# A change to a kernel

A Trainium2 kernel in Tile for eight cores. Each change is traced through the code before it is run; then its result is given, and at the end why.

## The inputs

From the reference program:

~~~python
kernel_name = 'mk_xattn_ffn_d1_seqx_r2_95a615'
~~~

The reference program's inputs, by name, type and shape, before any split over the cores:

~~~text
x: bfloat16 [1, 4096, 512]
ctx_1024: bfloat16 [1, 3202, 512]
L0_xattn_Wq: bfloat16 [512, 512]
L0_xattn_bq: bfloat16 [512]
L0_xattn_Wk: bfloat16 [512, 512]
L0_xattn_bk: bfloat16 [512]
L0_xattn_Wv: bfloat16 [512, 512]
L0_xattn_bv: bfloat16 [512]
L0_xattn_Wo: bfloat16 [512, 512]
L0_xattn_bo: bfloat16 [512]
L0_ffn_W_enc: bfloat16 [512, 1024]
L0_ffn_b_enc: bfloat16 [1024]
L0_ffn_W_s2c: bfloat16 [1024, 64]
L0_ffn_b_s2c: bfloat16 [64]
L0_ffn_Wr: bfloat16 [64, 8]
L0_ffn_br: bfloat16 [8]
L0_ffn_W1: bfloat16 [8, 64, 512]
L0_ffn_b1: bfloat16 [8, 512]
L0_ffn_W2: bfloat16 [8, 512, 64]
L0_ffn_b2: bfloat16 [8, 64]
L0_ffn_W_c2s: bfloat16 [64, 1024]
L0_ffn_b_c2s: bfloat16 [1024]
L0_ffn_W_dec: bfloat16 [1024, 512]
L0_ffn_b_dec: bfloat16 [512]
L0_ffn_ln_g: bfloat16 [512]
L0_ffn_ln_b: bfloat16 [512]
~~~

## The kernel

This version passes the check below.

~~~python
from concourse import mybir, bass
from concourse.masks import make_identity
BF = mybir.dt.bfloat16
F32 = mybir.dt.float32
ALU = mybir.AluOpType
ACTF = mybir.ActivationFunctionType
AX = mybir.AxisListType
SCALE = 32.0 ** -0.5
EPS = 1e-5
SH0, SH1, SH2 = 25.0, 38.0, 52.0
def input_shard_spec():
    return {}
def kernel(tc, ins, outs):
    nc = tc.nc
    out = outs[0]
    x, ctx = ins["x"], ins["ctx_1024"]
    W = {k.split("_", 2)[2]: ins[k] for k in ins if k.startswith("L0_")}
    with (
        tc.sbuf_pool(name="cst", bufs=1) as cst,
        tc.sbuf_pool(name="wk", bufs=2) as wk,
        tc.sbuf_pool(name="wf", bufs=2) as wf,
        tc.sbuf_pool(name="big", bufs=3) as big,
        tc.sbuf_pool(name="pp", bufs=4) as pp,
        tc.psum_pool(name="pS", bufs=3) as pS,
        tc.psum_pool(name="pX", bufs=1) as pX,
        tc.psum_pool(name="pO", bufs=1) as pO,
    ):
        build(tc, nc, out, x, ctx, W, cst, wk, wf, big, pp, pS, pX, pO)
def build(tc, nc, out, x, ctx, W, cst, wk, wf, big, pp, pS, pX, pO):
    V, A, G, T = nc.vector, nc.scalar, nc.gpsimd, nc.tensor
    MT = mybir.EngineType
    def mk(name, shape, dt=BF):
        return cst.tile(shape, dt, name=name)
    ident = mk("ident", [128, 128])
    wn = {}
    WT = {n: mk(f"{n}T", [128, 4, 512]) for n in ("Wk", "Wq", "Wv", "Wo")}
    def load_w(n, eng):
        wn[n] = big.tile([128, 4, 512], BF, name=f"{n}n", tag="big")
        eng.dma_start(out=wn[n][:], in_=W[n].rearrange("(m p) i -> p m i", p=128))
    man = tc.manual_schedule(engines={MT.PE, MT.Activation, MT.DVE, MT.Pool, MT.SP})
    man.__enter__()
    load_w("Wk", nc.scalar)
    pid = nc.sync.partition_id()
    xt = [mk(f"xt{t}", [128, 512]) for t in range(4)]
    ct = [mk(f"ct{t}", [128, 512]) for t in range(4)]
    def load_x(t):
        for b2 in range(2):
            nc.sync.dma_start(out=xt[t][64 * b2:64 * b2 + 64, :], in_=x[0, bass.ds(1024 * t + 512 * b2 + 64 * pid, 64), :])
    def load_c(t):
        if t < 3:
            nc.sync.dma_start(out=ct[t][:], in_=ctx[0, bass.ds(1024 * t + 128 * pid, 128), :])
        else:
            nc.sync.dma_start(out=ct[3][0:16, :], in_=ctx[0, bass.ds(3072 + 16 * pid, 16), :])
            nc.sync.dma_start(out=ct[3][16:18, :], in_=ctx[0, 3200:3202, :])
    def row1(ap):
        return ap.rearrange("(o n) -> o n", o=1)
    def bcast(t_, ap, n):
        nc.sync.dma_start(out=t_[:], in_=row1(ap[:]).broadcast_to([128, n]))
    load_x(0)
    load_c(0)
    e0 = mk("e0", [128, 512])
    V.memset(e0[:], 0.0)
    wrm = pX.tile([128, 512], F32, name="wrm", tag="XY")
    def warm(n):
        for _ in range(n):
            T.matmul(wrm[:], lhsT=e0[:, 128:256], rhs=e0[:], start=True, stop=True)
    one1 = mk("one1", [128, 1])
    V.memset(one1[:], 1.0)
    one1e = mk("one1e", [128, 1])
    A.activation(one1e[:], one1[:], ACTF.Exp, bias=-1.0)
    load_w("Wq", nc.scalar)
    ident_build(nc, ident)
    brow = {}
    for n in ("bk", "bq"):
        brow[n] = wf.tile([1, 512], BF, name=n + "r", tag="xn2" if n == "bk" else "xT2")
        nc.sync.dma_start(out=brow[n][:], in_=row1(W[n][:]))
    load_w("Wv", nc.sync)
    bvb = mk("bvb", [128, 512])
    bcast(bvb, W["bv"], 512)
    load_c(1)
    load_x(1)
    ones = mk("ones", [128, 32])
    V.memset(ones[:], 1.0)
    ones25 = mk("ones25", [128, 32])
    V.memset(ones25[:], 0.0)
    V.memset(ones25[0:2, :], 1.0)
    nhalf = mk("nhalf", [128, 1], F32)
    V.memset(nhalf[:], -0.5)
    stat = mk("stat", [128, 4], F32)
    msk = mk("msk", [128, 2, 64])
    G.memset(msk[:], 1.0)
    G.affine_select(msk[:].rearrange("p a (R i) -> p a R i", R=2), msk[:].rearrange("p a (R i) -> p a R i", R=2),
                    pattern=[[32, 2], [64, 2], [1, 32]], compare_op=ALU.is_ge, fill=0.0, base=0, channel_multiplier=-1)
    wenc = mk("wenc", [128, 4, 1024])
    ws2c = mk("ws2c", [128, 8, 64])
    w1a = mk("w1a", [65, 8, 512])
    w2 = mk("w2", [128, 32, 64])
    wc2s = mk("wc2s", [65, 1024])
    wdec = mk("wdec", [128, 8, 512])
    wra = mk("wra", [65, 8])
    bs2c = mk("bs2c", [64, 1])
    bs2cf = mk("bs2cf", [64, 1], F32)
    bob, gb, lbb = mk("bob", [128, 512]), mk("gb", [128, 512]), mk("lbb", [128, 512])
    rows = {n: mk(n, [128, ln]) for n, ln in (("benc", 1024), ("b2r", 512), ("bdec", 512))}
    gate_t = mk("gate_t", [128, 8])
    def late_loads():
        for t_ in rows.values():
            G.memset(t_[:], 0.0)
        sy = nc.sync
        load_w("Wo", sy)
        sy.dma_start(out=wenc[:], in_=W["W_enc"].rearrange("(k p) n -> p k n", p=128))
        load_c(2)
        load_x(2)
        sy.dma_start(out=rows["benc"][0:1, :], in_=row1(W["b_enc"][:]))
        sy.dma_start(out=ws2c[:], in_=W["W_s2c"].rearrange("(k p) n -> p k n", p=128))
        sy.dma_start(out=bs2c[:], in_=W["b_s2c"][:].rearrange("(n o) -> n o", o=1), allow_slow_non_contiguous=True)
        bcast(bob, W["bo"], 512)
        sy.dma_start(out=wra[0:64], in_=W["Wr"][:, :])
        sy.dma_start(out=wra[64:65], in_=row1(W["br"][:]))
        sy.dma_start(out=w1a[0:64], in_=W["W1"].rearrange("e m n -> m e n"))
        sy.dma_start(out=w1a[64:65], in_=W["b1"].rearrange("(o e) n -> o e n", o=1))
        sy.dma_start(out=w2[:], in_=W["W2"].rearrange("e (k p) n -> p (e k) n", p=128))
        sy.dma_start(out=rows["b2r"][0:1, :], in_=row1(W["b2"].rearrange("e m -> (e m)")))
        sy.dma_start(out=wc2s[0:64], in_=W["W_c2s"][:, :])
        sy.dma_start(out=wc2s[64:65], in_=row1(W["b_c2s"][:]))
        sy.dma_start(out=wdec[:], in_=W["W_dec"].rearrange("(k p) n -> p k n", p=128))
        sy.dma_start(out=rows["bdec"][0:1, :], in_=row1(W["b_dec"][:]))
        bcast(gb, W["ln_g"], 512)
        bcast(lbb, W["ln_b"], 512)
        load_x(3)
        load_c(3)
    evc = [0]
    def wtrans(n, eng=None):
        if n == "Wo":
            wop = big.tile([128, 4, 512], BF, name="wop", tag="big")
            for m in range(4):
                for h in range(2):
                    G.tensor_copy(wop[:, m, :].rearrange("p (a R c h) -> p h R a c", a=4, R=8, h=2)[:, h],
                                  wn[n][:, m, :].rearrange("p (R h a c) -> p h R a c", R=8, a=4, h=2)[:, h])
            yield 0.0, 0.0, 5.0, 0.35
        for k in range(4):
            if n == "Wo":
                ps = pO.tile([128, 512], BF, name="ps_wt", tag="o")
            else:
                ps = pS.tile([128, 512], BF, name="ps_wt", tag="S")
            for m in range(4):
                src = wop if n == "Wo" else wn[n]
                T.transpose(ps[:, 128 * m:128 * m + 128], src[:, m, 128 * k:128 * k + 128], ident[:])
            o, i = WT[n][:, k, :], ps[:]
            if n in ("Wq", "Wk"):
                o = o.rearrange("p (m S c) -> p S m c", m=4, S=8)
                i = i.rearrange("p (S m c) -> p S m c", m=4, S=8)
            if n != "Wo" and k % 2:
                A.activation(o, i, ACTF.Copy)
            else:
                V.tensor_copy(o, i)
            yield 0.35, 0.6, 0.0, 0.35
    bT = {n: mk(n + "T", [128, 4], F32) for n in ("bk", "bq")}
    def bias_t(n):
        bp = wf.tile([1, 512], BF, name=n + "p", tag="yg" if n == "bk" else "on")
        V.tensor_copy(bp[:].rearrange("p (m S c) -> p S m c", m=4, S=8), brow[n][:].rearrange("p (S m c) -> p S m c", m=4, S=8))
        ps = pO.tile([128, 4], F32, name="ps_b", tag="o")
        for m in range(4):
            T.matmul(ps[:, m:m + 1], lhsT=bp[:, 128 * m:128 * m + 128], rhs=one1[0:1, 0:1], start=(m == 0), stop=(m == 3), skip_group_check=True)
        V.tensor_copy(bT[n][:], ps[:])
    QT = [mk(f"QT{t}", [128, 2, 8, 32]) for t in range(4)]
    KT = [mk(f"KT{t}", [128, 8, 128 if t < 3 else 18]) for t in range(4)]
    VT = [mk(f"VT{t}", [128, 8, 64]) for t in range(3)] + [mk("VT3", [128, 64])]
    V25r = mk("V25r", [2, 8, 64])
    KT25 = mk("KT25", [128, 128])
    KT24 = mk("KT24", [128, 8, 16])
    V25 = mk("V25", [128, 64])
    V.memset(KT25[:], 0.0)
    V.memset(V25[:], 0.0)
    OR = [mk(f"OR{t}", [128, 4, 128]) for t in range(4)]
    LR = [mk(f"LR{t}", [128, 4, 128], F32) for t in range(4)]
    GT = [nc.dram_tensor(f"GT{t}", [8, 128, 512], BF) for t in range(3)] + [mk("GT3", [128, 8, 512])]
    shared = [t_[:] for t_ in (*QT, *KT, *VT, V25r, *OR, *LR, GT[3])] + [GT[t][:, :, :] for t in range(3)]
    def ln_stats(src, nm):
        st = wk.tile([128, 6], F32, name="st", tag="st")
        V.bn_stats(st[:], src)
        mv = wk.tile([128, 2], F32, name="mv", tag="mv" + nm)
        V.bn_aggr(mv[:], st[:])
        ve = wk.tile([128, 1], F32, name="ve", tag="ve")
        V.tensor_scalar(ve[:], mv[:, 1:2], EPS, None, ALU.add)
        rs = wk.tile([128, 1], F32, name="rs", tag="rs" + nm)
        G.tensor_tensor(rs[:], ve[:], nhalf[:], ALU.pow)
        return mv, rs
    win = [False]
    late = [False]
    def transp(src, n, dst, pool, tag):
        if win[0] or late[0]:
            pool, tag = pS, "S"
        ps = pool.tile([128, 4, 128], BF, name="ps_t", tag=tag)
        for k in range(4):
            T.transpose(ps[:, k, 0:n], src[0:n, 128 * k:128 * k + 128], ident[0:n, 0:n])
        V.tensor_copy(dst[:, :, 0:n], ps[:, :, 0:n])
    with tc.collective(replica_groups=[list(range(8))], shared_outs=shared, sems=16) as cc:
        sem_i = [0]
        def exchange(items):
            sem = cc.sems[sem_i[0]]
            sem_i[0] += 1
            tot = 0
            for o, i, pat, kind in items:
                sz = {"sizes": {"a": 4, "c": 8}} if "(a c) (S f)" in pat else {}
                tot += cc.remote_dma_broadcast_einops(o, i, remote_sem=sem, **{kind: pat}, **sz)
            cc.wait_inc(sem, tot, acquire=[it[0] for it in items])
        PQ = "R (S c) a f -> S (a c) R f"
        class Qkv:
            def __init__(self, t):
                self.t, self.nk = t, (128 if t < 3 else 18)
                self.early = t == 0
            def ps(self, shape, dt, nm):
                if self.early:
                    return pS.tile(shape, dt, name=nm, tag="S")
                return pO.tile(shape, dt, name=nm, tag="o")
            def c_t(self):
                self.cT = wk.tile([128, 4, 128], BF, name="cT", tag="cT")
                transp(ct[self.t], self.nk, self.cT, pO, "o")
            def k_mm(self):
                nk = self.nk
                self.ks = wk.tile([128, 4, 128], BF, name="ks", tag="ks")
                ps = self.ps([128, 4, 128], F32, "ps_k")
                for m in range(4):
                    for k in range(4):
                        T.matmul(ps[:, m, 0:nk], lhsT=WT["Wk"][:, k, 128 * m:128 * m + 128], rhs=self.cT[:, k, 0:nk],
                                 start=(m == 0 and k == 0), stop=(m == 3 and k == 3), skip_group_check=True)
                    if m == 1:
                        yield 0.5, None, 0.0, 0.5
                V.tensor_tensor(self.ks[:, :, 0:nk], ps[:, :, 0:nk], bT["bk"][:].unsqueeze(2).broadcast_to([128, 4, nk]), ALU.add)
            def ln(self):
                t = self.t
                mv, rs = ln_stats(xt[t][:], "q")
                self.xn = wk.tile([128, 512], BF, name="xn", tag="xn")
                V.tensor_scalar(self.xn[:], xt[t][:], mv[:, 0:1], rs[:], ALU.subtract, ALU.mult)
            def x_t(self):
                self.xT = wk.tile([128, 4, 128], BF, name="xT", tag="xT")
                transp(self.xn, 128, self.xT, pO, "o")
            def q_mm(self):
                self.qs = wk.tile([128, 4, 128], BF, name="qs", tag="qs")
                ps = self.ps([128, 4, 128], F32, "ps_q")
                for m in range(4):
                    for k in range(4):
                        T.matmul(ps[:, m, :], lhsT=WT["Wq"][:, k, 128 * m:128 * m + 128], rhs=self.xT[:, k, :],
                                 start=(m == 0 and k == 0), stop=(m == 3 and k == 3), skip_group_check=True)
                    if m == 1:
                        yield 0.5, None, 0.0, 0.5
                V.tensor_tensor(self.qs[:], ps[:], bT["bq"][:].unsqueeze(2).broadcast_to([128, 4, 128]), ALU.add)
            def v_mm(self):
                nk = self.nk
                self.vs = wk.tile([128, 512], BF, name="vs", tag="vs")
                ps = self.ps([128, 512], F32, "ps_v")
                for k in range(4):
                    T.matmul(ps[0:nk, :], lhsT=self.cT[:, k, 0:nk], rhs=WT["Wv"][:, k, :], start=(k == 0), stop=(k == 3))
                    if k == 1:
                        yield 0.5, None, 0.0, 0.5
                V.tensor_tensor(self.vs[0:nk, :], ps[0:nk, :], bvb[0:nk, :], ALU.add)
            def q_items(self):
                t = self.t
                return [(QT[t][64 * par:64 * par + 64, b], self.qs[:, :, 64 * b + 32 * par:64 * b + 32 * par + 32], PQ, "rearrange")
                        for b in range(2) for par in range(2)]
            def k_items(self):
                t = self.t
                return [(KT[t][64 * par:64 * par + 64], self.ks[:, :, 0:self.nk], PQ, "rearrange") for par in range(2)]
            def v_items(self):
                t = self.t
                if t < 3:
                    return [(VT[t][:], self.vs[:], "R p (S f) -> S p R f", "rearrange")]
                return [(VT[3][:], self.vs[0:16, :], "R p (S f) -> S (R p) f", "rearrange"),
                        (V25r[:], self.vs[16:18, :], "R p (S f) -> S p R f", "rearrange")]
            def steps(self, early=False):
                if not early:
                    self.c_t()
                    self.ln()
                    yield 0.3, 0.6, 0.7, 0.5
                yield from self.k_mm()
                yield 0.5, 0.9, 1.0, "w", 0.3
                self.x_t()
                yield 0.3, 0.6, 0.7, 0.5
                yield from self.q_mm()
                yield 0.5, 0.9, 0.3, 0.5
                yield from self.v_mm()
                exchange(self.k_items() + self.q_items() + self.v_items())
                yield 0.5, 0.9, 0.3, 0.3
        def klhs(j, v):
            p = slice(32 * v, 32 * v + 32)
            if j == 25:
                return KT25[p, :]
            if j == 24:
                return KT24[p].rearrange("p R k -> p (R k)")
            return KT[j // 8][p, j % 8, :]
        def vlhs(j, h):
            f = slice(32 * h, 32 * h + 32)
            if j == 25:
                return V25[:, f]
            if j == 24:
                return VT[3][:, f]
            return VT[j // 8][:, j % 8, f]
        def prep24():
            V.tensor_copy(KT24[:], KT[3][:, :, 0:16])
            V.tensor_copy(KT25[:, 0:2], KT[3][:, 0, 16:18])
            V.tensor_copy(V25[0:2, :], V25r[:, 0, :])
        def qk_exp(b, chunks):
            t, q0 = b // 2, 256 * (b % 2)
            P = pp.tile([128, 2, 2, 512], BF, name="P", tag="P")
            Qf = QT[t][:].rearrange("p b R i -> p (b R i)")
            S = [pS.tile([128, 2, 512], F32, name=f"S{par}", tag="S") for par in range(2)]
            ncol = chunks[-1][2] + 256 - chunks[-1][1]
            for j, c0, o0, _m in chunks:
                n = 256 - c0
                for par in range(2):
                    for h in range(2):
                        v = 2 * par + h
                        T.matmul(S[par][:, h, o0:o0 + n], lhsT=klhs(j, v), rhs=Qf[32 * v:32 * v + 32, q0 + c0:q0 + 256],
                                 start=True, stop=True, skip_group_check=True)
            for par in range(2):
                if b == 0 and chunks[0][0] == 0:
                    A.activation(P[:, par, :, 0:64], S[par][:, :, 0:64], ACTF.Exp, bias=-SH0, scale=SCALE)
                    A.activation(P[:, par, :, 64:ncol], S[par][:, :, 64:ncol], ACTF.Exp, bias=-SH1, scale=SCALE)
                else:
                    A.activation(P[:, par, :, 0:ncol], S[par][:, :, 0:ncol], ACTF.Exp, bias=-(SH1 if b == 0 else SH2), scale=SCALE)
            for j, c0, o0, m_ in chunks:
                if m_:
                    V.tensor_tensor(P[:, :, :, o0:o0 + 64], P[:, :, :, o0:o0 + 64], msk[:].unsqueeze(2).broadcast_to([128, 2, 2, 64]), ALU.mult)
            return P
        def av(XY, P, chunks, first, last):
            for ci, (j, c0, o0, _m) in enumerate(chunks):
                n = 256 - c0
                st = first and ci == 0
                sp = last and ci == len(chunks) - 1
                on = ones25 if j == 25 else ones
                for q in range(4):
                    h = q % 2
                    T.matmul(XY[32 * q:32 * q + 32, :, c0:256], lhsT=(vlhs(j, h) if q < 2 else on[:]),
                             rhs=P[:, :, h, o0:o0 + n], start=st, stop=sp, skip_group_check=True)
        def groups_of(b):
            groups = []
            nf = min(4 * b, 24)
            for j in range(0, nf, 2):
                groups.append([(j, 0, 0, False), (j + 1, 0, 256, False)])
            if b < 6:
                groups.append([(4 * b, 0, 0, True), (4 * b + 1, 64, 256, True), (4 * b + 3, 192, 448, True)])
                groups.append([(4 * b + 2, 128, 0, True)])
            elif b == 6:
                groups.append([(24, 0, 0, True), (25, 64, 256, True)])
            else:
                groups.append([(24, 0, 0, False), (25, 0, 256, False)])
            return groups
        bufs = {}
        def evac(b, XY):
            t, b2 = b // 2, b % 2
            if b2 == 0:
                bufs[t] = (wk.tile([64, 8, 2, 2, 32], BF, name="os", tag="os"), wk.tile([128, 8, 2, 2, 32], F32, name="ls", tag="ls"))
            os_, ls_ = bufs[t]
            V.tensor_copy(os_[:, :, b2], XY[0:64].rearrange("p a (s i) -> p s a i", s=8))
            if b == 7:
                A.activation(ls_[64:128, :, b2], XY[64:128].rearrange("p a (s i) -> p s a i", s=8), ACTF.Copy)
            else:
                V.tensor_copy(ls_[64:128, :, b2], XY[64:128].rearrange("p a (s i) -> p s a i", s=8))
            if b2 == 1:
                PO = "R (a c) (S f) -> S (R c) a f"
                items = [(OR[t][h:128:2], os_[32 * h:32 * h + 32].rearrange("p s b a i -> p (s b a i)"), PO, "rearrange") for h in range(2)]
                items += [(LR[t][h:128:2], ls_[64 + 32 * h:96 + 32 * h].rearrange("p s b a i -> p (s b a i)"), PO, "rearrange") for h in range(2)]
                exchange(items)
        def ffn(t):
            pcnt = [0]
            def ps1(shape, dt, nm):
                if late[0] or win[0]:
                    return pS.tile(shape, dt, name=nm, tag="S")
                return pO.tile(shape, dt, name=nm, tag="o")
            xb = wf.tile([128, 512], F32, name="xb", tag="xb")
            G.tensor_tensor(xb[:], xt[t][:], bob[:], ALU.add)
            rl = wf.tile([128, 128], F32, name="rl", tag="rl")
            on = wf.tile([128, 4, 128], BF, name="on", tag="on")
            V.reciprocal(rl[:], LR[t][:, 0])
            V.tensor_tensor(on[:], OR[t][:], rl[:].unsqueeze(1).broadcast_to([128, 4, 128]), ALU.mult)
            yield 0.0, 0.0, 2.2, 0.55
            ps = ps1([128, 512], F32, "ps_o")
            for k in range(4):
                T.matmul(ps[:], lhsT=on[:, k, :], rhs=WT["Wo"][:, k, :], start=(k == 0), stop=(k == 3))
                if k == 1:
                    yield 0.55, None, 0.0, 0.55
            x1 = wf.tile([128, 512], F32, name="x1", tag="x1")
            V.tensor_tensor(x1[:], ps[:], xb[:], ALU.add)
            mv, rs = ln_stats(x1[:], "f")
            xn = wf.tile([128, 512], BF, name="xn2", tag="xn2")
            V.tensor_scalar(xn[:], x1[:], mv[:, 0:1], rs[:], ALU.subtract, ALU.mult)
            G.tensor_tensor(x1[:], x1[:], lbb[:], ALU.add)
            jk = wf.tile([128, 128], F32, name="jk", tag="jk")
            V.scalar_tensor_tensor(jk[:], LR[t][:, 0], 1e-5, rl[:],
                                   ALU.mult, ALU.add, accum_out=stat[:, t:t + 1])
            yield 0.55, 1.0, 4.0, "w", 0.3
            xT = wf.tile([128, 4, 128], BF, name="xT2", tag="xT2")
            transp(xn, 128, xT, pO, "o")
            yield 0.3, 0.6, 0.7, 0.45
            def sigm(ps, sg, hf):
                th = wf.tile([128, 4, 128], BF, name="th", tag="th")
                A.activation(th[:], ps[:], ACTF.Tanh, scale=0.5)
                V.tensor_scalar(sg[:, 4 * hf:4 * hf + 4], th[:], 0.5, 0.5, ALU.mult, ALU.add)
            sg = wf.tile([128, 8, 128], BF, name="sge", tag="sge")
            for hf in range(2):
                ps = ps1([128, 4, 128], F32, "ps_e")
                for m4 in range(4):
                    m = 4 * hf + m4
                    for k in range(4):
                        T.matmul(ps[:, m4, :], lhsT=wenc[:, k, 128 * m:128 * m + 128], rhs=xT[:, k, :],
                                 start=(m4 == 0 and k == 0), stop=False, skip_group_check=True)
                    T.matmul(ps[:, m4, :], lhsT=rows["benc"][:, 128 * m:128 * m + 128], rhs=e0[:, 0:128], start=False, stop=(m4 == 3), skip_group_check=True)
                    if m4 < 3:
                        yield 0.38, None, 0.0, 0.4
                sigm(ps, sg, hf)
                if hf:
                    yield 0.38, -1, -1, "w", 0.55
                else:
                    yield 0.38, -1, -1, 0.4
            ps = ps1([64, 128], F32, "ps_s")
            for m in range(8):
                T.matmul(ps[:], lhsT=ws2c[:, m, :], rhs=sg[:, m, :], start=(m == 0), stop=(m == 7))
            ca = wf.tile([65, 128], BF, name="ca", tag="ca")
            V.memset(ca[64:65, :], 1.0)
            V.tensor_scalar(ca[0:64, :], ps[:], bs2cf[:], None, ALU.add)
            yield 0.55, 0.6, 0.8, 0.1
            pr = ps1([128, 8], F32, "ps_r")
            T.matmul(pr[:], lhsT=ca[:], rhs=wra[:], start=True, stop=True)
            lg = wf.tile([128, 8], F32, name="lg", tag="lg")
            V.tensor_copy(lg[:], pr[:])
            hs = big.tile([128, 8, 512], BF, name="hs", tag="big")
            def w1(e):
                ph = ps1([128, 4, 128], F32, "ps_h")
                for m in range(4):
                    T.matmul(ph[:, m, :], lhsT=w1a[:, e, 128 * m:128 * m + 128], rhs=ca[:],
                             start=(m == 0), stop=(m == 3), skip_group_check=True)
                if late[0] and e % 2:
                    A.activation(hs[:, e, :], ph[:].rearrange("p m f -> p (m f)"), ACTF.Relu)
                else:
                    V.tensor_scalar(hs[:, e, :], ph[:].rearrange("p m f -> p (m f)"), 0.0, None, ALU.max)
            m8 = wf.tile([128, 8], F32, name="m8", tag="m8")
            V.max(m8[:], lg[:])
            ex = wf.tile([128, 8], F32, name="ex", tag="ex")
            V.tensor_scalar(ex[:], lg[:], m8[:, 0:1], None, ALU.subtract)
            yield 0.1, 0.5, 0.0, "w", 0.35
            g8 = wf.tile([128, 8], F32, name="g8", tag="g8")
            sm = wf.tile([128, 1], F32, name="sm", tag="sm")
            for e in range(8):
                w1(e)
                if e == 2:
                    A.activation(ex[:], ex[:], ACTF.Exp)
                if e == 4:
                    V.scalar_tensor_tensor(g8[:], lg[:], m8[:, 1:2], ex[:], ALU.is_ge, ALU.mult, accum_out=sm[:])
                    V.reciprocal(sm[:], sm[:])
                    V.tensor_scalar(g8[:], g8[:], sm[:], None, ALU.mult)
                if e < 7:
                    yield 0.35, 0.85, 0.0, "w", 0.35
                else:
                    yield 0.35, 0.85, 0.0, 0.5
            py = ps1([128, 8, 64], F32, "ps_y")
            T.matmul(py[:], lhsT=e0[:, 0:128], rhs=rows["b2r"][:], start=True, stop=False, skip_group_check=True)
            for e in range(8):
                for m in range(4):
                    T.matmul(py[:, e, :], lhsT=hs[:, e, 128 * m:128 * m + 128], rhs=w2[:, 4 * e + m, :],
                             start=False, stop=(e == 7 and m == 3), skip_group_check=True)
                if e in (1, 3, 5):
                    yield 0.45, None, 0.0, 0.45
            yg = wf.tile([128, 8, 64], BF, name="yg", tag="yg")
            V.tensor_tensor(yg[:], py[:], g8[:].unsqueeze(2).broadcast_to([128, 8, 64]), ALU.mult)
            yo = wf.tile([128, 64], BF, name="yo", tag="yo")
            with nc.allow_low_precision("the expert sum is rounded once"):
                V.tensor_reduce(yo[:], yg[:].rearrange("p e m -> p m e"), axis=AX.X, op=ALU.add)
            yield 0.45, 0.9, 2.0, "w", 0.15
            pe_ = ps1([64, 128], BF, "ps_eo")
            T.transpose(pe_[:], yo[:], ident[:])
            ea = wf.tile([65, 128], BF, name="ea", tag="ea")
            V.memset(ea[64:65, :], 1.0)
            V.tensor_copy(ea[0:64, :], pe_[:])
            yield 0.1, 0.5, 0.7, 0.35
            sg = wf.tile([128, 8, 128], BF, name="sgc", tag="sgc")
            for hf in range(2):
                ps = ps1([128, 4, 128], F32, "ps_c")
                for m4 in range(4):
                    m = 4 * hf + m4
                    T.matmul(ps[:, m4, :], lhsT=wc2s[:, 128 * m:128 * m + 128], rhs=ea[:],
                             start=(m4 == 0), stop=(m4 == 3), skip_group_check=True)
                sigm(ps, sg, hf)
                yield 0.35, -1, -1, 0.35 if hf == 0 else 0.5
            pd = ps1([128, 512], F32, "ps_d")
            T.matmul(pd[:], lhsT=e0[:, 0:128], rhs=rows["bdec"][:], start=True, stop=False)
            for m in range(8):
                T.matmul(pd[:], lhsT=sg[:, m, :], rhs=wdec[:, m, :], start=False, stop=(m == 7))
                if m in (0, 2, 4, 6):
                    yield 0.55, None, 0.0, 0.55
            if t < 3:
                dd = wf.tile([128, 512], F32, name="dd", tag="dd")
                V.tensor_copy(dd[:], pd[:])
                pd = dd
            mv, rs = ln_stats(pd[:], "d")
            dg = wf.tile([128, 512], F32, name="dg", tag="dg")
            V.scalar_tensor_tensor(dg[:], pd[:], mv[:, 0:1], gb[:], ALU.subtract, ALU.mult)
            ot = wf.tile([128, 512], BF, name="ot", tag="ot")
            V.scalar_tensor_tensor(ot[:], dg[:], rs[:], x1[:], ALU.mult, ALU.add)
            yield 0.3, 0.95, 3.9, 0.0
            if t < 3:
                exchange([(GT[t][:, :, :], ot[:], "R p f -> S R p f", "repeat")])
            for b2 in range(2):
                r0 = 1024 * t + 512 * b2
                if t < 3:
                    nc.sync.dma_start(out=out[0, r0:r0 + 512, :].rearrange("(R r) f -> R r f", R=8), in_=GT[t][:, 64 * b2:64 * b2 + 64, :])
                else:
                    p = slice(64 * b2, 64 * b2 + 64)
                    exchange([(GT[t][p], ot[p], "R p f -> S p R f", "repeat")])
                    nc.sync.dma_start(out=out[0, r0:r0 + 512, :].rearrange("(R r) f -> r R f", R=8), in_=GT[t][p])
            yield 0.0, 0.0, 0.0
        def run(g):
            for _ in g:
                pass
        q0 = Qkv(0)
        warm(7)
        run(wtrans("Wk"))
        q0.c_t()
        bias_t("bk")
        run(q0.k_mm())
        exchange(q0.k_items())
        q0.ln()
        warm(2)
        run(wtrans("Wq"))
        q0.x_t()
        bias_t("bq")
        run(q0.q_mm())
        exchange(q0.q_items())
        run(wtrans("Wv"))
        run(q0.v_mm())
        exchange(q0.v_items())
        q1 = Qkv(1)
        q1.c_t()
        q1.ln()
        V.tensor_copy(e0[0:1, 0:128], one1[0:1, 0:1].broadcast_to([1, 128]))
        man.__exit__(None, None, None)
        tc.no_sync_barrier()
        late_loads()
        slots = [(b, gi, ch) for b in range(8) for gi, ch in enumerate(groups_of(b))]
        first_slot = {}
        for i, (b, gi, ch) in enumerate(slots):
            if gi == 0:
                first_slot[b] = i
        NS = len(slots)
        jobs = [
            [q1.steps(True), 0, 0.0],
            [wtrans("Wo"), 2, 0.0],
            [Qkv(2).steps(), first_slot[2] + 1, 0.0],
            [ffn(0), first_slot[2] + 3, 0.0, None, None],
            [Qkv(3).steps(), first_slot[4] + 1, 0.0],
            [ffn(1), first_slot[4] + 3, 0.0, None, None],
            [ffn(2), first_slot[6] + 3, 0.0, None, None],
        ]
        for jb in jobs:
            jb.extend([None] * (5 - len(jb)))
            jb.append(0.3)
        jobs[6][4] = jobs[3]
        clk = {"pe": 0.0, "act": 0.0, "bank": 0.0}
        held = [None]
        def step(job):
            r = next(job[0], None)
            if r is None:
                print("job", jobs.index(job), "done", clk)
                job[0] = None
                held[0] = None
                return
            pe, hold, rdy = r[:3]
            job[3] = len(r) > 3 and r[3] == "w"
            job[5] = r[-1] if len(r) > 3 else 0.3
            clk["pe"] += pe
            if win[0]:
                job[2] = clk["pe"] + rdy
                return
            held[0] = job if hold is None else None
            if hold == -1:
                clk["act"] = max(clk["act"], clk["pe"]) + 0.5
                clk["bank"] = clk["act"] + 0.2
                job[2] = clk["act"] + 0.6
            else:
                if hold is not None:
                    clk["bank"] = clk["pe"] + hold
                job[2] = clk["pe"] + rdy
        def live(job, i):
            return job[0] is not None and i >= job[1] and (job[4] is None or job[4][0] is None)
        def side(i, limit, s_free=None):
            while clk["pe"] < limit:
                best = None
                for job in jobs:
                    if live(job, i) and (held[0] is job or held[0] is None):
                        at = max(job[2], clk["pe"], 0.0 if held[0] is job else clk["bank"])
                        if at + job[5] <= limit and (best is None or at < best[0] - 0.25):
                            best = (at, job)
                if best is None:
                    break
                clk["pe"] = best[0]
                step(best[1])
            if s_free is not None and held[0] is None:
                for job in jobs:
                    if live(job, i) and job[3] and job[2] <= max(clk["pe"], s_free):
                        clk["pe"] = max(clk["pe"], s_free)
                        win[0] = True
                        step(job)
                        win[0] = False
                        break
        prev = None
        XYs = {}
        e_prev = (0.0, 0.0)
        man = tc.manual_schedule(engines={MT.PE, MT.Activation})
        man.__enter__()
        for i, (b, gi, ch) in enumerate(slots):
            if b == 6 and gi == 0:
                prep24()
            P = qk_exp(b, ch)
            ncol = ch[-1][2] + 256 - ch[-1][1]
            nqk = sum(256 - c[1] for c in ch)
            clk["pe"] = max(clk["pe"], e_prev[0]) + 0.12 + nqk / 1950.0
            h = 0.06 + 2 * ncol / 1200.0
            s0 = max(clk["act"], clk["pe"])
            clk["act"] = s0 + 2 * h
            e_cur = (s0 + h, s0 + 2 * h)
            side(i, e_prev[1] + 0.3, e_prev[1])
            if prev is not None:
                pb, pgi, pch, pP, pl = prev
                if pgi == 0:
                    XYs[pb] = pX.tile([128, 2, 256], F32, name="XY", tag="XY")
                av(XYs[pb], pP, pch, pgi == 0, pl)
                clk["pe"] = max(clk["pe"], e_prev[1]) + 0.12 + 2 * sum(256 - c[1] for c in pch) / 1950.0
                if pl:
                    evac(pb, XYs[pb])
            e_prev = e_cur
            side(i, e_cur[1] - 0.25)
            last = i + 1 == NS or slots[i + 1][0] != b
            prev = (b, gi, ch, P, last)
            if i == 2:
                V.tensor_copy(bs2cf[:], bs2c[:])
        print("LEFT", [k for k, jb in enumerate(jobs) if jb[0] is not None], clk)
        pb, pgi, pch, pP, pl = prev
        av(XYs[pb], pP, pch, False, True)
        evac(pb, XYs[pb])
        if held[0] is not None:
            while held[0] is not None:
                step(held[0])
        man.__exit__(None, None, None)
        late[0] = True
        g3 = ffn(3)
        rest = [jb[0] for jb in jobs if jb[0] is not None]
        run(g3)
        for g in rest:
            run(g)
def ident_build(nc, ident):
    make_identity(nc, ident[:])
~~~

## The check

Each version is built for the chip and then run in the instruction-level simulator with its race detector on. The run must end, and the outputs must be finite and agree with the reference within bounds. A version can fail by a data race, a semaphore race, a deadlock, NaN or inf, wrong values, a read of memory that it has not written, or a refusal by the build. The simulator fills memory that was never written with NaN and refuses most reads of bytes that still belong to an earlier tile. Tile gives a tile its slot at its first write; tiles of one tag take their slots in the order in which the code first writes them, while other ready work may be reordered; a deadlock over slots is found when the kernel is built.

## Change 1, to the kernel above

~~~diff
--- before.py
+++ after.py
@@ -103,14 +103,19 @@
     bob, gb, lbb = mk("bob", [128, 512]), mk("gb", [128, 512]), mk("lbb", [128, 512])
     rows = {n: mk(n, [128, ln]) for n, ln in (("benc", 1024), ("b2r", 512), ("bdec", 512))}
     gate_t = mk("gate_t", [128, 8])
-    def late_loads():
+    def mid_loads():
         for t_ in rows.values():
             G.memset(t_[:], 0.0)
-        sy = nc.sync
-        load_w("Wo", sy)
-        sy.dma_start(out=wenc[:], in_=W["W_enc"].rearrange("(k p) n -> p k n", p=128))
+        load_w("Wo", nc.sync)
         load_c(2)
         load_x(2)
+    def late_loads(gate):
+        sy = nc.sync
+        V.tensor_copy(wenc[0:1, 0, 0:1], gate[0:1, 0:1])
+        V.tensor_copy(rows["benc"][0:1, 0:1], gate[0:1, 0:1])
+        V.tensor_copy(ws2c[0:1, 0, 0:1], gate[0:1, 0:1])
+        V.tensor_copy(w1a[0:1, 0, 0:1], gate[0:1, 0:1])
+        sy.dma_start(out=wenc[:], in_=W["W_enc"].rearrange("(k p) n -> p k n", p=128))
         sy.dma_start(out=rows["benc"][0:1, :], in_=row1(W["b_enc"][:]))
         sy.dma_start(out=ws2c[:], in_=W["W_s2c"].rearrange("(k p) n -> p k n", p=128))
         sy.dma_start(out=bs2c[:], in_=W["b_s2c"][:].rearrange("(n o) -> n o", o=1), allow_slow_non_contiguous=True)
@@ -189,7 +194,7 @@
     win = [False]
     late = [False]
     def transp(src, n, dst, pool, tag):
-        if win[0] or late[0]:
+        if win[0]:
             pool, tag = pS, "S"
         ps = pool.tile([128, 4, 128], BF, name="ps_t", tag=tag)
         for k in range(4):
@@ -281,6 +286,8 @@
                 yield 0.5, 0.9, 0.3, 0.5
                 yield from self.v_mm()
                 exchange(self.k_items() + self.q_items() + self.v_items())
+                if early:
+                    late_loads(self.vs)
                 yield 0.5, 0.9, 0.3, 0.3
         def klhs(j, v):
             p = slice(32 * v, 32 * v + 32)
@@ -363,9 +370,9 @@
                 items += [(LR[t][h:128:2], ls_[64 + 32 * h:96 + 32 * h].rearrange("p s b a i -> p (s b a i)"), PO, "rearrange") for h in range(2)]
                 exchange(items)
         def ffn(t):
-            pcnt = [0]
+            tail = t == 3
             def ps1(shape, dt, nm):
-                if late[0] or win[0]:
+                if tail or win[0]:
                     return pS.tile(shape, dt, name=nm, tag="S")
                 return pO.tile(shape, dt, name=nm, tag="o")
             xb = wf.tile([128, 512], F32, name="xb", tag="xb")
@@ -391,7 +398,7 @@
                                    ALU.mult, ALU.add, accum_out=stat[:, t:t + 1])
             yield 0.55, 1.0, 4.0, "w", 0.3
             xT = wf.tile([128, 4, 128], BF, name="xT2", tag="xT2")
-            transp(xn, 128, xT, pO, "o")
+            transp(xn, 128, xT, pS if tail else pO, "S" if tail else "o")
             yield 0.3, 0.6, 0.7, 0.45
             def sigm(ps, sg, hf):
                 th = wf.tile([128, 4, 128], BF, name="th", tag="th")
@@ -535,7 +542,7 @@
         V.tensor_copy(e0[0:1, 0:128], one1[0:1, 0:1].broadcast_to([1, 128]))
         man.__exit__(None, None, None)
         tc.no_sync_barrier()
-        late_loads()
+        mid_loads()
         slots = [(b, gi, ch) for b in range(8) for gi, ch in enumerate(groups_of(b))]
         first_slot = {}
         for i, (b, gi, ch) in enumerate(slots):
@@ -643,9 +650,11 @@
         man.__exit__(None, None, None)
         late[0] = True
         g3 = ffn(3)
-        rest = [jb[0] for jb in jobs if jb[0] is not None]
+        for k in (1, 2, 3, 4, 5):
+            if jobs[k][0] is not None:
+                run(jobs[k][0])
         run(g3)
-        for g in rest:
-            run(g)
+        if jobs[6][0] is not None:
+            run(jobs[6][0])
 def ident_build(nc, ident):
     make_identity(nc, ident[:])
~~~

### Trace

1. The diff, hunk by hunk.
- `late_loads()` splits. `mid_loads()` keeps the three `rows` memsets, `load_w("Wo", nc.sync)` (tag "big"), `load_c(2)` and `load_x(2)`. `late_loads(gate)` adds four one-element VectorE copies into `wenc`, `rows["benc"]`, `ws2c` and `w1a`, then issues the remaining loads, `bs2c` among them.
- `transp` tests only `win[0]` (pools pS "S" and pO "o").
- `Qkv.steps` calls `late_loads(self.vs)` after its last exchange when `early`.
- `ffn`: `tail = t == 3` replaces `late[0]` in `ps1` and picks the pool for the `xT2` transpose.
- The call before the slot loop becomes `mid_loads()`.
- The tail runs leftover jobs 1 to 5, then `g3`, then job 6.

2. New operands. `V.tensor_copy(wenc[0:1, 0, 0:1], gate[0:1, 0:1])` copies one bf16 element from SBUF to SBUF on partition 0. The element-alignment rule in the Trainium skill's page on SBUF is met, and no PSUM is touched. `gate` is `self.vs`, written by `V.tensor_tensor(self.vs[0:nk, :], ...)` at the end of `v_mm` with nk = 128, so its bytes exist before the copies. The full DMAs into `wenc`, `ws2c` and `w1a` overwrite the seeded element, and Tile orders that write after the copy. For `benc`, the order is memset, copy, row DMA. This closes.

3. The "big" tag. It has three slots, first written in the order Wk, Wq, Wv, Wo, wop, then `hs`. `load_w("Wo")` stays in `mid_loads`, before `wtrans("Wo")`, so that order is unchanged.

4. Who reads the tiles of `late_loads`, and is each read traced after the call? The call is now inside a generator, so its place depends on the `clk` model. The readers are `ffn` (gb, lbb, wenc, ws2c, bob and others), `load_x(3)`/`load_c(3)` users in `Qkv(3)`, and one line of the slot loop: `if i == 2: V.tensor_copy(bs2cf[:], bs2c[:])`. That line has a fixed place, so the number of steps that job 0 has taken by the end of i = 2 must be counted.

5. Job 0's steps, for `q1.steps(True)`:
- (1) half of k_mm, `0.5, None, 0.0, 0.5`
- (2) rest of k_mm, `0.5, 0.9, 1.0, "w", 0.3`
- (3) x_t, `0.3, 0.6, 0.7, 0.5`
- (4) half of q_mm
- (5) rest of q_mm
- (6) half of v_mm
- (7) rest of v_mm, the exchange, then `late_loads`.

The call therefore needs seven `next` calls.

6. i = 0: the chunks are (0,0,0), (1,64,256), (3,192,448), so ncol = 512 and nqk = 512. pe = 0.12 + 0.263 = 0.383; h = 0.913; act = 2.209; e_cur = (1.296, 2.209). The first `side` has limit 0.3 and runs nothing, and job 0's `job[3]` is still None. The second has limit 1.959. Step (1) starts at 0.383 and leaves pe = 0.883 with the job held. Step (2) needs 0.883 + 0.5 = 1.383, which fits, and sets pe = 1.383, bank = 2.283, job[2] = 2.383 and job[3] True. Step (3) would need 2.383 + 0.3 = 2.683 > 1.959, so the loop breaks. Two steps are done.

7. i = 1: the chunk is (2,128,0), so ncol = 128. pe = 1.383 + 0.12 + 0.066 = 1.568; h = 0.273; act = 2.756; e_cur = (2.483, 2.756). `side` has limit 2.509, and 2.683 exceeds it. The window test asks 2.383 <= max(1.568, 2.209), which is false. The `av` of slot 0 sets pe = 2.209 + 0.12 + 0.525 = 2.854. The second `side` has limit 2.506, already passed. Still two steps.

8. i = 2: b = 1, two full chunks, ncol = 512. pe = 2.854 + 0.383 = 3.237; act = 5.064; e_cur = (4.150, 5.064). `side` has limit 3.056, already passed. The window test is 2.383 <= 3.237, true, so step (3) runs with `win` set: pe = 3.537, job[2] = 4.237, job[5] = 0.5. The `av` of slot 1 gives pe = 3.537 + 0.12 + 0.131 = 3.788, and `evac(0)` runs. The second `side` has limit 4.814. Job 1 (`wtrans("Wo")`, start 2) is ready at 3.788, earlier than 4.237 - 0.25, so it takes its first step, costing 0 pe with bank = 3.788. Job 0 then starts step (4) at 4.237, with 4.737 <= 4.814; pe = 4.737 and the job is held. Step (5) would need 5.237 > 4.814, so the loop breaks. Four steps are done.

9. Next comes `if i == 2:`, which traces `V.tensor_copy(bs2cf[:], bs2c[:])`. Has anything written `bs2c` by then? `mk("bs2c", [64, 1])` only declares it, and there is no memset. Its sole writer is `sy.dma_start(out=bs2c[:], ...)` in `late_loads`, which waits for step (7). Steps (5) to (7) need about 1.5 more of pe time in later slots. Before the change that DMA was traced ahead of the slot loop.

10. Can Tile's ordering rescue it? Dependencies follow trace order: the copy is traced first, so the later DMA becomes a write after a read, ordered behind the copy. DVE is outside the manual schedule's engine set, but reordering respects that edge. The copy reads 64 partitions of `bs2c` that were never written, and the tile has no slot from a first write at that point. `bs2cf` is never refreshed, and every `ffn` adds it into `ca`.

11. Remaining places. `ffn(0)` starts at `first_slot[2] + 3` = 9, while b = 2 at slot 6 already reads QT[1] from job 0's exchange, so its weight loads plausibly precede it. In the tail, leftover jobs go through pO one after another and `g3` through pS; each generator finishes one PSUM tile before the next one's first write, so no slot cycle shows. `late[0]` still selects the Relu engine in `w1`, and both forms compute the same values.

12. Forecast: the certain fault is the read of `bs2c` before its only write. It follows from build-time Python arithmetic, so it holds on every schedule. It is met as an unwritten read, ahead of any NaN that would then reach `ca` and the output. A refusal over the missing slot, or NaN reported first, are the nearer alternatives.

Verdict before the run: it reads memory that it has not written, or goes out of bounds (chance of passing: 4 in 100).

### Result

The version read memory that it had not written, or went out of bounds.

~~~text
concourse.bass_interp.WorkerFailure: Worker process crashed during simulation: 1 (exit code 1), 2 (exit code 1), 3 (exit code 1), 4 (exit code 1), 5 (exit code 1), 6 (exit code 1), 7 (exit code 1), 8 (exit code 1)
Worker 1 raised RuntimeError: Attempt to read data for sbuf tensor bs2c_182 (id: 40) accessed memory that's uninitialized
(The other workers' errors are in this exception's `raised`, and on stderr.)
~~~

## Trying a fix

Step 9 found this fault: the message's `bs2c_182` is the tile that the slot loop's `if i == 2:` copy reads. Tying `V.tensor_copy(bs2cf[:], bs2c[:])` to the DMA inside `late_loads` keeps it behind its writer at whatever slot job 0 reaches its seventh step.

~~~diff
--- before.py
+++ after.py
@@ -120,4 +120,5 @@
         sy.dma_start(out=ws2c[:], in_=W["W_s2c"].rearrange("(k p) n -> p k n", p=128))
         sy.dma_start(out=bs2c[:], in_=W["b_s2c"][:].rearrange("(n o) -> n o", o=1), allow_slow_non_contiguous=True)
+        V.tensor_copy(bs2cf[:], bs2c[:])
         bcast(bob, W["bo"], 512)
         sy.dma_start(out=wra[0:64], in_=W["Wr"][:, :])
@@ -639,6 +640,4 @@
             last = i + 1 == NS or slots[i + 1][0] != b
             prev = (b, gi, ch, P, last)
-            if i == 2:
-                V.tensor_copy(bs2cf[:], bs2c[:])
         print("LEFT", [k for k, jb in enumerate(jobs) if jb[0] is not None], clk)
         pb, pgi, pch, pP, pl = prev
~~~

The DMA writes all 64 partitions before the copy reads them. By the `clk` arithmetic, job 0 takes step (7) in the first `side` of i = 5, before slot 6 reads `QT[1]` and before `ffn(0)` may start at slot 9, so the other late tiles are written in time. No tile or slot is added. The remaining risk is a second fault in the reordered tail, which the early stop could have hidden. Chance of passing: 88 in 100.

The patched version passed the check.

The run confirms that the patched version passes in the simulator; it was not run on a chip. The patch cures the fault: the DMA now produces what the copy reads, and the whole split stays, with `bs2c` still loaded late. It gives up only the fixed place of the copy at `i == 2`. The run did not test the try's count that places the call at i = 5, and the code shows no other reader to move.

## Why change 1 failed

Tile derives dependencies from trace order. A reader traced ahead of a tile's only writer gets no producer, and the later DMA becomes a write after that read. The order comes from the code, and the rule that refuses unwritten memory comes from the check.

In the original kernel `late_loads()` stood before the slot loop, so the load was traced ahead of the copy whatever the clock model chose.

A chip would be harmed too (not run): `bs2cf` would hold leftover SBUF bytes and is never refreshed, and every `ffn` adds it into `ca`.

The trace in hindsight. The forecast was right. Steps 4 to 9 decided it: step 4 singled out the reader at a fixed slot, steps 5 to 8 counted four of the seven generator steps, and step 9 found the sole writer still ahead. Recounted, the clock values agree: 1.383 after slot 0's steps, 2.854 and 3.788 after the two `av` calls, 4.737 at the end of slot 2.

The result settles step 12's alternatives: the build accepted the kernel, and the unwritten read was reported before any NaN. Step 11 held `ffn(0)`'s weight loads only plausibly in time; the patched version keeps those loads in `late_loads` and the changed tail order, so neither fails there.

To carry over. When a block of loads moves into a generator step whose place a build-time clock decides, list every reader of each loaded tile and count whether a reader at a fixed slot, such as `if i == 2`, is traced before that step.
